# A change to a kernel

A Trainium2 kernel in Tile for eight cores. Each change is traced through the code before it is run; then its result is given, and at the end why.

## The inputs

From the reference program:

~~~python
kernel_name = 'mk_conv_preact_d2_conv_nhwc1024_r4_c8eeff'
~~~

The reference program's inputs, by name, type and shape, before any split over the cores:

~~~text
x: bfloat16 [32, 16, 16, 256]
L0_conv_Wq: bfloat16 [256, 256]
L0_conv_Wk: bfloat16 [256, 256]
L0_conv_Wv: bfloat16 [256, 256]
L0_conv_bv: bfloat16 [256]
L0_conv_Wo: bfloat16 [256, 256]
L0_conv_bo: bfloat16 [256]
L0_conv_logit_scale: bfloat16 [16, 1, 1]
L0_conv_cpb_w1: bfloat16 [128, 2]
L0_conv_cpb_b1: bfloat16 [128]
L0_conv_cpb_w2: bfloat16 [16, 128]
L1_conv_w_qkv0: bfloat16 [256, 768]
L1_conv_w_out0: bfloat16 [256, 256]
L1_conv_w_qkv1: bfloat16 [256, 768]
L1_conv_w_out1: bfloat16 [256, 256]
~~~

## The kernel

This version passes the check below.

~~~python
import math
from contextlib import ExitStack
import numpy as np
import ml_dtypes
from concourse.kernels.custom_comms.operand import get_peer_info
from concourse.libnrt import ArmIdentity
from concourse import mybir
import concourse.bass as bass
F32 = mybir.dt.float32
BF = mybir.dt.bfloat16
AF = mybir.ActivationFunctionType
ALU = mybir.AluOpType
NI = 4
SKEW = 3
P2P = (2, 3)
NODE = 128
PAS = {a.logical: a.pa for a in (ArmIdentity(i, n=NODE) for i in range(NODE))}
SAFE = 4.0
def input_shard_spec():
    return {"x": (("core_a", "core_b", "hbm"), None, None, None)}
def _consts():
    p = np.arange(128)
    cols = {}
    parts = []
    n = 0
    def add(name, a):
        nonlocal n
        full = np.zeros((128, a.shape[1]), np.float32)
        full[: a.shape[0]] = a
        cols[name] = (n, a.shape[1])
        n += a.shape[1]
        parts.append(full)
    q = np.arange(128)
    w, r, c = q // 64, (q // 8) % 8, q % 8
    src = r * 16 + (8 * w + c + 4) % 16
    P1 = np.zeros((128, 128))
    P1[src, q] = 1
    add("P1", P1)
    add("ident", np.eye(128))
    add("P2", P1.T)
    ss = np.zeros((128, 2, 32))
    for ch in range(2):
        for j in range(32):
            ss[:, ch, j] = (j % 16) == ch * 8 + p // 16
    add("ss", ss.reshape(128, 64))
    bd = ((p[:, None] % 32) // 16 == np.arange(32)[None, :] // 16) / 16.0
    add("bd", bd)
    vm = np.zeros((128, 2, 256))
    for s in range(2):
        vm[:, s, :] = (((p // 16) % 2) == s)[:, None]
    add("vm", vm.reshape(128, 512))
    m = np.zeros((16, 16), np.int32)
    cnt = 0
    for hs in ((0, -8), (-8, -4), (-4, None)):
        for ws in ((0, -8), (-8, -4), (-4, None)):
            m[hs[0] : hs[1], ws[0] : ws[1]] = cnt
            cnt += 1
    m = m.reshape(2, 8, 2, 8).transpose(0, 2, 1, 3).reshape(2, 2, 64)
    wm = np.zeros((2, 64, 2, 64))
    for t in range(2):
        for ww in range(2):
            wm[ww, :, t, :] = m[t, ww][:, None] == m[t, ww][None, :]
    add("wm", wm.reshape(128, 128))
    bi = np.zeros((64, 2, 2, 128))
    hc = p // 16
    for ch in range(2):
        for par in range(2):
            for j in range(32):
                bi[j, ch, par] = (hc + ch * 8 == j % 16) & (hc % 2 == par)
        for j in range(16):
            bi[32 + j, ch, 0] = hc + ch * 8 == j
    add("bi", bi.reshape(64, 512))
    add("one2", np.ones((2, 128)))
    qd = ((q // 8) % 8 // 4) * 2 + (q % 8) // 4
    ga = np.zeros((128, 128))
    for g in range(4):
        for ww in range(2):
            ga[32 * g + 8 * ww] = w == ww
            for k in range(4):
                ga[32 * g + 8 * ww + 1 + k] = (w == ww) & (qd == k)
    add("ga", ga)
    cb = np.concatenate(parts, 1).astype(ml_dtypes.bfloat16)
    grp = (p[:, None] // 8 == p[None, :] // 8).astype(np.float32)
    G = grp / 8.0
    v = np.arange(7, -8, -1, dtype=np.float32) / 7 * 8.0
    f = np.sign(v) * np.log2(np.abs(v) + 1.0) / 3.0
    f = np.broadcast_to(f, (128, 15))
    mk = np.zeros((128, 4))
    for k in range(2):
        mk[:, k] = (p // 16) % 2 == k
        mk[:, 2 + k] = (p // 32) % 2 == k
    cf = np.concatenate([G, mk], 1).astype(np.float32)
    f = np.array(f, np.float32)
    pen = np.zeros((128, 2, 4, 64))
    qd = qd[:64]
    for t in range(2):
        for ww in range(2):
            for k in range(4):
                ok = wm[ww, np.argmax(qd == k), t, :]
                for g in range(4):
                    pen[32 * g + 8 * ww + 1 + k, t] = (ok - 1) * 4096.0
    pen = pen.reshape(128, 512).astype(ml_dtypes.bfloat16)
    return cb, cols, cf, pen, f
def kernel(tc, ins, outs):
    nc = tc.nc
    out = outs[0]
    x = ins["x"]
    cb_np, cols, cf_np, pen_np, f_np = _consts()
    cb_d = nc.inline_tensor(cb_np, name="cb_tab")
    cf_d = nc.inline_tensor(cf_np, name="cf_tab")
    f_d = nc.inline_tensor(f_np, name="f_tab")
    pen_d = nc.inline_tensor(pen_np, name="pen_tab")
    with ExitStack() as es:
        const = es.enter_context(tc.sbuf_pool(name="const", bufs=1))
        big = es.enter_context(tc.sbuf_pool(name="big", bufs=1))
        wk = es.enter_context(tc.sbuf_pool(name="wk", bufs=1))
        sm = es.enter_context(tc.sbuf_pool(name="sm", bufs=8))
        ps = es.enter_context(tc.psum_pool(name="ps", bufs=4))
        pS = es.enter_context(tc.psum_pool(name="pS", bufs=1))
        x_sb = const.tile([128, NI, 2, 256], BF, name="x_sb")
        cb = const.tile([128, cb_np.shape[1]], BF, name="cb")
        cf = const.tile([128, cf_np.shape[1]], F32, name="cf")
        w4 = const.tile([128, 4, 2, 256], BF, name="w4")
        xf = x.rearrange("b h w c -> (h w) b c")
        def ld_x(eng, dst, b0, b1, part):
            if part == 0:
                eng.dma_start(out=dst[:, b0:b1, 0, :], in_=xf[64:192, b0:b1])
            elif part == 1:
                eng.dma_start(out=dst[0:64, b0:b1, 1, :], in_=xf[192:256, b0:b1])
            else:
                eng.dma_start(out=dst[64:128, b0:b1, 1, :], in_=xf[0:64, b0:b1])
        def ld_w(eng, dst, i):
            nm_ = ["Wq", "Wk", "Wv", "Wo"][i]
            eng.dma_start(out=dst[:, i, :, :], in_=ins["L0_conv_" + nm_].rearrange("(a p) i -> p a i", p=128))
        def ld_small(engs, small):
            ls, w1, b1, w2, f15 = small
            engs[0].dma_start(out=w1[:], in_=ins["L0_conv_cpb_w1"][:, :])
            engs[1].dma_start(out=b1[:], in_=ins["L0_conv_cpb_b1"].rearrange("(p o) -> p o", o=1))
            engs[0].dma_start(out=f15[:], in_=f_d[:, :])
            engs[2].dma_start(out=ls[0:16, :], in_=ins["L0_conv_logit_scale"].rearrange("h a b -> h (a b)"))
            engs[3].dma_start(out=w2[:], in_=ins["L0_conv_cpb_w2"][:, :])
        def small_tiles(pool, tag):
            return [
                pool.tile([p, n], dt, name=nm_, tag=nm_ if tag is None else f"{tag}{nm_}")
                for p, n, nm_, dt in (
                    (16, 1, "ls", BF),
                    (128, 2, "w1", BF),
                    (128, 1, "b1", BF),
                    (16, 128, "w2", BF),
                    (128, 15, "f15", F32),
                )
            ]
        tc.mark_branch_hint_location("row_maxima", "LikelyTaken", [mybir.EngineType.PE])
        small = small_tiles(const, None)
        lsr = const.tile([1, 16], BF, name="lsr")
        bv = const.tile([128, 2], BF, name="bv")
        bo = const.tile([1, 256], BF, name="bo")
        nc.sync.dma_start(out=lsr[:], in_=ins["L0_conv_logit_scale"].rearrange("h a b -> (a b) h"))
        nc.scalar.dma_start(out=cb[:, 0:256], in_=cb_d[:, 0:256])
        ld_x(nc.sync, x_sb, 0, 1, 0)
        ld_x(nc.scalar, x_sb, 0, 1, 1)
        ld_x(nc.sync, x_sb, 0, 1, 2)
        nc.scalar.preload_act_table_set("natural_log_exp_and_others")
        ld_small([nc.gpsimd, nc.gpsimd, nc.gpsimd, nc.gpsimd], small)
        nc.gpsimd.dma_start(out=cf[:], in_=cf_d[:, :])
        ld_w(nc.sync, w4, 0)
        ld_w(nc.scalar, w4, 1)
        for i in range(3):
            ld_x(nc.sync, x_sb, 1, 2, i)
        ld_w(nc.scalar, w4, 2)
        nc.sync.dma_start(out=cb[:, 256:], in_=cb_d[:, 256:])
        for i in range(3):
            ld_x(nc.sync, x_sb, 2, NI, i)
        ld_w(nc.sync, w4, 3)
        nc.gpsimd.dma_start(out=bv[:], in_=ins["L0_conv_bv"].rearrange("(c p) -> p c", p=128))
        nc.gpsimd.dma_start(out=bo[:], in_=ins["L0_conv_bo"].rearrange("(o c) -> o c", o=1))
        wqkv = const.tile([128, 2, 2, 768], BF, name="wqkv")
        wout = const.tile([128, 2, 2, 256], BF, name="wout")
        for i in range(2):
            nc.sync.dma_start(out=wqkv[:, i, :, :], in_=ins[f"L1_conv_w_qkv{i}"].rearrange("(k p) o -> p k o", p=128))
        for i in range(2):
            nc.sync.dma_start(out=wout[:, i, :, :], in_=ins[f"L1_conv_w_out{i}"].rearrange("(k p) o -> p k o", p=128))
        class K:
            pass
        def views(cb, cf, x, w4, small):
            def C(name):
                o, n = cols[name]
                return cb[:, o : o + n]
            K.ident, K.P1, K.P2, K.bd, K.one2, K.ga = C("ident"), C("P1"), C("P2"), C("bd"), C("one2"), C("ga")
            K.ssm = C("ss").rearrange("p (c j) -> p c j", c=2)
            K.vm = C("vm").rearrange("p (s c) -> p s c", s=2)
            K.wm = C("wm").rearrange("p (t n) -> p t n", t=2)
            K.bi = C("bi").rearrange("p (c a n) -> p c a n", c=2, a=2)
            K.G1, K.mq = cf[:, 0:128], cf[:, 130:132]
            K.x, K.w4 = x, w4
            K.ls, K.w1, K.b1, K.w2, K.f15 = small
        wz = const.tile([128, 512], BF, name="wz")
        nc.vector.memset(wz[:], 0.0)
        pw = ps.tile([128, 512], F32, name="pw", tag="mm")
        for i in range(5):
            nc.tensor.matmul(pw[:], wz[:, 0:128], wz[:], start=True, stop=True)
        epsb = const.tile([128, 1], F32, name="epsb")
        nc.vector.memset(epsb[:], 1e-5)
        c40 = const.tile([128, 1], F32, name="c40")
        nc.vector.memset(c40[:], 40.0)
        marks = {}
        m8 = const.tile([128, 1], F32, name="m8")
        nc.vector.memset(m8[:], -8.0)
        lsf = const.tile([64, 1], F32, name="lsf")
        nc.vector.memset(lsf[:], 8.0 * math.log(2.0))
        nm = const.tile([128, NI, 512], BF, name="nm")
        nc.vector.memset(nm[:], 0.0)
        lmax = const.tile([1, 1], F32, name="lmax")
        nc.vector.tensor_reduce(lmax[:], lsr[:], axis=mybir.AxisListType.X, op=ALU.max)
        flag = const.tile([1, 1], mybir.dt.int32, name="flag")
        nc.vector.tensor_scalar(flag[:], lmax[:], SAFE, None, op0=ALU.is_gt)
        wT = const.tile([128, 2, 4, 256], BF, name="wT")
        def weight_T(i):
            pt = ps.tile([128, 2, 256], BF, name="pt", tag="mm")
            for k in range(2):
                for a in range(2):
                    nc.tensor.transpose(pt[:, k, a * 128 : (a + 1) * 128], K.w4[:, i, a, k * 128 : (k + 1) * 128], K.ident)
            if i % 2:
                nc.scalar.copy(wT[:, :, i, :], pt[:])
            else:
                nc.vector.tensor_copy(wT[:, :, i, :], pt[:])
        E = const.tile([128, 4, 2, 4, 64], BF, name="E")
        th = const.tile([128, 16, 64], F32, name="th")
        def log_scale():
            nc.vector.tensor_scalar(
                lsf[0:16, :], K.ls[:], math.log(100.0), 8.0 * math.log(2.0), op0=ALU.min, op1=ALU.add
            )
        def setup_sigma(loop=False):
            w1f = const.tile([128, 3], F32, name="w1f", tag="w1f")
            nc.vector.tensor_copy(w1f[:, 0:2], K.w1[:])
            nc.vector.tensor_copy(w1f[:, 2:3], K.b1[:])
            pre = const.tile([128, 15, 15], F32, name="pre", tag="pre")
            pre2 = const.tile([128, 15, 15], F32, name="pre2", tag="pre2")
            nc.vector.tensor_scalar(
                pre[:], K.f15[:].unsqueeze(2).to_broadcast([128, 15, 15]), w1f[:, 0:1], w1f[:, 2:3], op0=ALU.mult, op1=ALU.add
            )
            nc.vector.scalar_tensor_tensor(
                pre2[:], K.f15[:].unsqueeze(1).to_broadcast([128, 15, 15]), w1f[:, 1:2], pre[:], op0=ALU.mult, op1=ALU.add
            )
            hT = const.tile([128, 8, 15, 8], BF, name="hT", tag="hT")
            for cn in range(8):
                if cn % 2:
                    nc.scalar.activation(hT[:, cn], pre2[:, :, 7 - cn : 15 - cn], AF.Relu)
                else:
                    nc.vector.tensor_scalar_max(hT[:, cn], pre2[:, :, 7 - cn : 15 - cn], 0.0)
            w2p = ps.tile([128, 16], BF, name="w2p", tag="mm")
            nc.tensor.transpose(w2p[:], K.w2[:], K.ident[0:16, 0:16])
            w2T = const.tile([128, 16], BF, name="w2T", tag="w2T")
            nc.vector.tensor_copy(w2T[:], w2p[:])
            yield
            thv = th[:].rearrange("p (g c a) n -> p c g a n", g=4, c=2)
            if loop:
                with tc.For_i(0, 8, 1) as rn:
                    hs = wk.tile([128, 8, 8, 8], BF, name="hs", tag="B1")
                    nc.vector.tensor_copy(hs[:], hT[:, :, bass.ds(7 - rn, 8), :])
                    pb = ps.tile([128, 8, 16], F32, name="pb", tag="mm")
                    for cn in range(8):
                        for w in range(2):
                            nc.tensor.matmul(
                                pb[w * 64 : w * 64 + 64, cn, :],
                                hs[:, cn].rearrange("p a b -> p (a b)"),
                                w2T[:],
                                start=True,
                                stop=True,
                            )
                    for c in range(2):
                        nc.vector.tensor_scalar(
                            thv[:, c, :, :, bass.ds(rn * 8, 8)],
                            pb[:].rearrange("p n (c g a) -> p c g a n", c=2, g=4)[:, c],
                            -40.0,
                            40.0,
                            op0=ALU.max,
                            op1=ALU.add,
                        )
            for half in range(0 if loop else 2):
                pb = ps.tile([128, 32, 16], F32, name="pb", tag="mm")
                for nn in range(32):
                    n = half * 32 + nn
                    rn, cn = n // 8, n % 8
                    lt = hT[:, cn, 7 - rn : 15 - rn, :].rearrange("p a b -> p (a b)")
                    for w in range(2):
                        marks["pb"] = nc.tensor.matmul(pb[w * 64 : w * 64 + 64, nn, :], lt, w2T[:], start=True, stop=True)
                for c in range(2):
                    nc.scalar.activation(
                        thv[:, c, :, :, half * 32 : half * 32 + 32],
                        pb[:].rearrange("p n (c g a) -> p c g a n", c=2, g=4)[:, c],
                        AF.Relu,
                        bias=c40[:],
                    )
            yield
            yield
            yield
            with ExitStack() as order:
                if not loop:
                    order.enter_context(tc.issue_after(marks["a"].ins))
                for hv in [slice(0, 16)] if loop else [slice(0, 8), slice(8, 16)]:
                    thf = th[:, hv].rearrange("p h n -> p (h n)")
                    nc.scalar.activation(thf, thf, AF.Exp, scale=-1.0, bias=c40[:])
                    nc.scalar.activation(thf, thf, AF.Ln, bias=1.0)
                    nc.scalar.activation(thf, thf, AF.Exp, scale=-1.0)
        def setup_E():
            yield from setup_sigma()
            e0 = const.tile([128, 4, 4, 64], BF, name="e0")
            for hv in (slice(0, 2), slice(2, 4)):
                nc.scalar.activation(
                    e0[:, hv].rearrange("p g c n -> p (g c n)"),
                    th[:, hv.start * 4 : hv.stop * 4].rearrange("p h n -> p (h n)"),
                    AF.Exp,
                    scale=16.0,
                    bias=m8[:],
                )
                for g in range(hv.start, hv.stop):
                    for t in range(2):
                        nc.gpsimd.tensor_tensor(
                            E[:, g, t], e0[:, g], K.wm[:, t].unsqueeze(1).to_broadcast([128, 4, 64]), op=ALU.mult
                        )
            yield
        xc = const.tile([128, NI, 2, 256], F32, name="xc")
        def setup_c():
            bvb = const.tile([128, 2, 128], BF, name="bvb")
            nc.gpsimd.tensor_copy(bvb[:], bv[:].unsqueeze(2).to_broadcast([128, 2, 128]))
            cp = ps.tile([128, 256], F32, name="cp", tag="mm")
            for k in range(2):
                nc.tensor.matmul(cp[:], bvb[:, k, :], wT[:, k, 3, :], start=(k == 0), stop=False)
            nc.tensor.matmul(cp[:], K.one2[0:1, :], bo[:], start=False, stop=True)
            cs = const.tile([128, 256], F32, name="cs")
            nc.scalar.copy(cs[:], cp[:])
            for i in range(NI):
                nc.gpsimd.tensor_add(xc[:, i], x_sb[:, i], cs[:].unsqueeze(1).to_broadcast([128, 2, 256]))
        vaug = [const.tile([128, 2, 16, 17], BF, name=f"vaug{i}") for i in range(NI)]
        every = big.tile([128, NI, 8, 512], BF, name="every")
        o_all = big.tile([128, NI, 2, 256], BF, name="o_all")
        def group_norm_T(src_tok, perm, b):
            pt = ps.tile([128, 2, 256], BF, name="pt2", tag="mm")
            for k in range(2):
                for t in range(2):
                    nc.tensor.transpose(
                        pt[:, k, t * 128 : (t + 1) * 128], src_tok[:, t, k * 128 : (k + 1) * 128], perm
                    )
            xT = wk.tile([128, 2, 256], BF, name="xT", tag=f"A{b}")
            nc.vector.tensor_copy(xT[:], pt[:])
            yield
            st = sm.tile([128, 2, 6], F32, name="st")
            ag = sm.tile([128, 2, 2], F32, name="ag")
            sv = sm.tile([128, 2, 1], F32, name="sv")
            for k in range(2):
                nc.vector.bn_stats(st[:, k], xT[:, k, :])
            for k in range(2):
                nc.vector.bn_aggr(ag[:, k], st[:, k])
            nc.vector.tensor_mul(sv[:], ag[:, :, 0:1], ag[:, :, 0:1])
            nc.vector.tensor_add(ag[:, :, 1:2], ag[:, :, 1:2], sv[:])
            gp = ps.tile([128, 2, 2], F32, name="gp", tag="mm")
            with ExitStack() as order:
                if "pb" in marks:
                    order.enter_context(tc.issue_after(marks.pop("pb").ins))
                nc.tensor.matmul(gp[:].rearrange("p a b -> p (a b)"), K.G1, ag[:].rearrange("p a b -> p (a b)"), start=True, stop=True)
            yield
            mm = sm.tile([128, 2], F32, name="mm_")
            m2 = sm.tile([128, 2], F32, name="m2")
            a = sm.tile([128, 2], F32, name="a")
            nc.scalar.copy(mm[:], gp[:, :, 0])
            nc.scalar.square(m2[:], gp[:, :, 0])
            nc.vector.tensor_sub(m2[:], gp[:, :, 1], m2[:])
            nc.scalar.activation(m2[:], m2[:], AF.Ln, bias=epsb[:])
            marks["a"] = nc.scalar.activation(a[:], m2[:], AF.Exp, scale=-0.5)
            xn = wk.tile([128, 2, 256], BF, name="xn", tag=f"B{b}")
            for k in range(2):
                nc.vector.tensor_scalar(
                    xn[:, k, :], xT[:, k, :], mm[:, k : k + 1], a[:, k : k + 1], op0=ALU.subtract, op1=ALU.mult
                )
            yield
            return xn
        def values(b, xn):
            va = vaug[b]
            pv = ps.tile([128, 2, 256], F32, name="pv", tag="mm")
            for t in range(2):
                for k in range(2):
                    nc.tensor.matmul(
                        pv[:, t, :], xn[:, k, t * 128 : (t + 1) * 128], wT[:, k, 2, :], start=(k == 0), stop=(k == 1)
                    )
            nc.scalar.copy(va[:, :, :, 0:16], pv[:].rearrange("p t (h e) -> p t h e", h=16))
        def front(b, with_v, xi):
            xn = yield from group_norm_T(xi, K.P1, b)
            qk = wk.tile([128, 2, 2, 256], BF, name="qk", tag=f"F{b}")
            for i in range(2):
                pq = ps.tile([128, 2, 256], F32, name="pq", tag="mm")
                for mch in range(2):
                    for k in range(2):
                        nc.tensor.matmul(
                            pq[:, mch, :], wT[:, k, i, mch * 128 : (mch + 1) * 128], xn[:, k, :], start=(k == 0), stop=(k == 1)
                        )
                nc.scalar.copy(qk[:, i], pq[:])
            sq = wk.tile([128, 2, 2, 256], BF, name="sq", tag=f"G{b}")
            for i in range(2):
                (nc.gpsimd if with_v and b else nc.vector).tensor_mul(sq[:, i], qk[:, i], qk[:, i])
            yield
            if with_v:
                values(b, xn)
                yield
            if b == 0 and with_v:
                log_scale()
            pss = ps.tile([64, 256], F32, name="pss", tag="mm")
            for i in range(2):
                for k in range(2):
                    nc.tensor.matmul(pss[i * 32 : i * 32 + 32, :], K.ssm[:, k, :], sq[:, i, k, :], start=(k == 0), stop=(k == 1))
            r = wk.tile([64, 256], BF, name="r", tag=f"R{b}")
            rl = wk.tile([64, 256], F32, name="rl", tag=f"D{b}")
            nc.vector.tensor_scalar_max(rl[:], pss[:], 1e-24)
            nc.scalar.activation(rl[:], rl[:], AF.Ln, scale=65536.0)
            nc.scalar.activation(r[:], rl[:], AF.Exp, scale=-0.5, bias=lsf[:])
            yield
            qh = wk.tile([128, 2, 2, 256], BF, name="qh", tag=f"G{b}")
            kh = wk.tile([128, 2, 256], BF, name="kh", tag=f"C{b}")
            prk = ps.tile([128, 2, 256], F32, name="prk", tag="mm")
            for c in range(2):
                nc.tensor.matmul(prk[:, c, :], K.bi[32:48, c, 0, :], r[32:48, :], start=True, stop=True, tile_position=(32, 0))
            nc.vector.tensor_mul(kh[:], qk[:, 1], prk[:])
            for c in range(2):
                prq = ps.tile([128, 2, 256], F32, name="prq", tag="mm")
                for a in range(2):
                    nc.tensor.matmul(prq[:, a, :], K.bi[0:16, c, a, :], r[0:16, :], start=True, stop=True, tile_position=(0, 0))
                nc.vector.tensor_mul(qh[:, c], qk[:, 0, c, :].unsqueeze(1).to_broadcast([128, 2, 256]), prq[:])
            yield
            S = [pS.tile([128, 2, 2, 2, 64], F32, name=f"S{g}") for g in range(4)]
            if with_v:
                for g in range(4):
                    nc.tensor.matmul(
                        S[g][:].rearrange("p t c a n -> p (t c a n)"),
                        K.ga[g * 32 : g * 32 + 32, :],
                        nm[g * 32 : g * 32 + 32, b, :],
                        start=True,
                        stop=False,
                        tile_position=(g * 32, 0),
                    )
            for c in range(2):
                for t in range(2):
                    for w in range(2):
                        o = t * 128 + w * 64
                        for g in range(4):
                            last = nc.tensor.matmul(
                                S[g][w * 64 : w * 64 + 64, t, c],
                                kh[g * 32 : g * 32 + 32, c, o : o + 64],
                                qh[g * 32 : g * 32 + 32, c, :, o : o + 64],
                                start=not with_v,
                                stop=not with_v or c + t == 2,
                                tile_position=(g * 32, w * 64),
                            )
            if with_v and b == 0:
                marks["S"] = last
            yield
            return S
        def layer0(b):
            S = yield from front(b, True, K.x[:, b])
            va = vaug[b]
            pe = wk.tile([128, 4, 512], BF, name="pe", tag=f"I{b}")
            P = wk.tile([128, 4, 2, 2, 2, 64], BF, name="P", tag=f"H{b}")
            for g in range(4):
                nc.scalar.activation(pe[:, g], S[g][:].rearrange("p t c a n -> p (t c a n)"), AF.Exp)
                nc.vector.tensor_mul(
                    P[:, g].rearrange("p t c a n -> p (t c a n)"), pe[:, g], E[:, g].rearrange("p t c n -> p (t c n)")
                )
            yield
            osb = wk.tile([128, 2, 256], BF, name="osb", tag=f"A{b}")
            for t in range(2):
                po = ps.tile([128, 16, 17], F32, name="po", tag="mm")
                for g in range(4):
                    for c in range(2):
                        for a in range(2):
                            h = c * 8 + g * 2 + a
                            for w in range(2):
                                sl = slice(w * 64, w * 64 + 64)
                                nc.tensor.matmul(
                                    po[sl, h, :],
                                    P[sl, g, t, c, a, :],
                                    va[sl, t, h, :],
                                    start=True,
                                    stop=True,
                                    tile_position=(w * 64, w * 64),
                                )
                rec = sm.tile([128, 16, 1], F32, name="rec")
                nc.vector.reciprocal(rec[:], po[:, :, 16:17])
                nc.vector.tensor_mul(
                    osb[:, t, :].rearrange("p (h e) -> p h e", h=16), po[:, :, 0:16], rec[:].to_broadcast([128, 16, 16])
                )
            yield
            pT = ps.tile([128, 2, 256], BF, name="pT", tag="mm")
            for t in range(2):
                for k in range(2):
                    nc.tensor.transpose(pT[:, k, t * 128 : (t + 1) * 128], osb[:, t, k * 128 : (k + 1) * 128], K.P2)
            oT = wk.tile([128, 2, 256], BF, name="oT", tag=f"B{b}")
            nc.vector.tensor_copy(oT[:], pT[:])
            yield
            pz = ps.tile([128, 2, 256], F32, name="pz", tag="mm")
            for t in range(2):
                for k in range(2):
                    nc.tensor.matmul(
                        pz[:, t, :], oT[:, k, t * 128 : (t + 1) * 128], wT[:, k, 3, :], start=(k == 0), stop=(k == 1)
                    )
            x1 = wk.tile([128, 2, 256], BF, name="x1", tag=f"J{b}")
            nc.vector.tensor_add(x1[:], pz[:], xc[:, b])
            yield
            return x1
        def layer1(b, x1):
            xr = yield from group_norm_T(x1, K.ident, b)
            xcl = wk.tile([128, 2, 256], BF, name="xcl", tag=f"C{b}")
            nc.gpsimd.tensor_copy(
                xcl[:].rearrange("p k (j i) -> p k j i", j=16), xr[:].rearrange("p k (i j) -> p k j i", j=16)
            )
            order = [(1, xr), (0, xcl)]
            qm = wk.tile([128, 2, 4, 256], BF, name="qm", tag=f"F{b}")
            kv = wk.tile([128, 2, 2, 512], BF, name="kv", tag=f"G{b}")
            km = wk.tile([128, 2, 2, 8, 2, 32], BF, name="km", tag=f"I{b}")
            for br, xn in order:
                for t in range(2):
                    pk = ps.tile([128, 512], F32, name="pk", tag="mm")
                    for k in range(2):
                        nc.tensor.matmul(
                            pk[:], xn[:, k, t * 128 : (t + 1) * 128], wqkv[:, br, k, 256:768], start=(k == 0), stop=(k == 1)
                        )
                    nc.scalar.copy(kv[:, br, t, :], pk[:])
                    nc.gpsimd.tensor_mul(
                        km[:, br, t],
                        kv[:, br, t, 0:256].rearrange("p (h e) -> p h e", h=8).unsqueeze(2).to_broadcast([128, 8, 2, 32]),
                        K.vm[:, :, 0:32].unsqueeze(1).to_broadcast([128, 8, 2, 32]),
                    )
                yield
                for hh in range(2):
                    pq = ps.tile([128, 2, 256], F32, name="pq1", tag="mm")
                    for hq in range(2):
                        for k in range(2):
                            nc.tensor.matmul(
                                pq[:, hq, :], wq2[:, br, k, hh * 2 + hq, :], xn[:, k, :], start=(k == 0), stop=(k == 1)
                            )
                    for s in range(2):
                        nc.scalar.activation(
                            qm[:, br, hh * 2 : hh * 2 + 2].rearrange("p h (i s j) -> p h i s j", s=2, j=16)[:, :, :, s, :],
                            pq[:].rearrange("p h (i s j) -> p h i s j", s=2, j=16)[:, :, :, s, :],
                            AF.Copy,
                            scale=K.mq[:, s : s + 1],
                        )
                yield
            M = [pS.tile([128, 2, 2, 4, 32], F32, name=f"M{g}", tag=f"S{g}") for g in range(4)]
            for br, xn in order:
                for t in range(2):
                    for hq in range(4):
                        for hp in range(2):
                            h = hq * 2 + hp
                            for g in range(4):
                                sl = slice(g * 32, g * 32 + 32)
                                nc.tensor.matmul(
                                    M[g][hp * 64 : hp * 64 + 64, br, t, hq],
                                    km[sl, br, t, h].rearrange("p s e -> p (s e)"),
                                    kv[sl, br, t, 256 + h * 32 : 288 + h * 32],
                                    start=True,
                                    stop=True,
                                    tile_position=(g * 32, hp * 64),
                                )
                yield
            Ms = wk.tile([128, 4, 2, 2, 4, 32], BF, name="Ms", tag=f"H{b}")
            for g in range(4):
                nc.vector.tensor_mul(
                    Ms[:, g].rearrange("p b t c e -> p (b t c) e"),
                    M[g][:].rearrange("p b t c e -> p (b t c) e"),
                    K.bd.unsqueeze(1).to_broadcast([128, 16, 32]),
                )
            yield
            oTs = [None, None]
            for br, xn in order:
                pO = ps.tile([128, 2, 256], F32, name="pO", tag="mm")
                for g in range(4):
                    for t in range(2):
                        o = t * 128 + g * 32
                        for hq in range(4):
                            for hp in range(2):
                                cg = (hq % 2) * 2 + hp
                                sl = slice(hp * 64, hp * 64 + 64)
                                nc.tensor.matmul(
                                    pO[cg * 32 : cg * 32 + 32, hq // 2, o : o + 32],
                                    Ms[sl, g, br, t, hq, :],
                                    qm[sl, br, hq, o : o + 32],
                                    start=True,
                                    stop=True,
                                    tile_position=(hp * 64, cg * 32),
                                )
                oT = wk.tile([128, 2, 256], BF, name=f"oT1_{br}", tag=f"{'DA'[br]}{b}")
                if br == 0:
                    nc.scalar.copy(
                        oT[:].rearrange("p k (i j) -> p k i j", j=16), pO[:].rearrange("p k (j i) -> p k i j", j=16)
                    )
                else:
                    nc.scalar.copy(oT[:], pO[:])
                oTs[br] = oT
                yield
            py = ps.tile([128, 2, 256], F32, name="py", tag="mm")
            for t in range(2):
                for j, (br, k) in enumerate([(1, 0), (1, 1), (0, 0), (0, 1)]):
                    nc.tensor.matmul(
                        py[:, t, :], oTs[br][:, k, t * 128 : (t + 1) * 128], wout[:, br, k, :], start=(j == 0), stop=(j == 3)
                    )
                if b == NI - 1:
                    nc.vector.tensor_add(o_all[:, b, t], py[:, t], x1[:, t])
            if b < NI - 1:
                nc.vector.tensor_add(o_all[:, b], py[:], x1[:])
        def run(gen):
            while True:
                try:
                    next(gen)
                except StopIteration as e:
                    return e.value
        def row_maxima():
            cb_g = wk.tile([128, cb_np.shape[1]], BF, name="cb_g", tag="G2")
            cf_g = wk.tile([128, cf_np.shape[1]], F32, name="cf_g", tag="A2")
            x_g = wk.tile([128, NI, 2, 256], BF, name="x_g", tag="H2")
            w4_g = wk.tile([128, 2, 2, 256], BF, name="w4_g", tag="I2")
            sm_g = small_tiles(wk, "g")
            nc.sync.dma_start(out=cb_g[:], in_=cb_d[:, :])
            nc.sync.dma_start(out=cf_g[:], in_=cf_d[:, :])
            for i in range(3):
                ld_x(nc.sync, x_g, 0, NI, i)
            for i in range(2):
                ld_w(nc.sync, w4_g, i)
            ld_small([nc.sync] * 4, sm_g)
            views(cb_g, cf_g, x_g, w4_g, sm_g)
            for i in range(2):
                weight_T(i)
            run(setup_sigma(True))
            log_scale()
            pen = wk.tile([128, 512], BF, name="pen", tag="D1")
            nc.sync.dma_start(out=pen[:], in_=pen_d[:, :])
            LB = [wk.tile([128, 4, 4, 64], F32, name=f"LB{t}", tag=f"{'GH'[t]}1") for t in range(2)]
            wmb = wk.tile([128, 2, 64], F32, name="wmb", tag="J1")
            nc.vector.tensor_scalar(wmb[:], K.wm, 30000.0, -30008.0, op0=ALU.mult, op1=ALU.add)
            for t in range(2):
                for g in range(4):
                    nc.vector.scalar_tensor_tensor(
                        LB[t][:, g],
                        th[:, g * 4 : g * 4 + 4, :],
                        16.0,
                        wmb[:, t].unsqueeze(1).to_broadcast([128, 4, 64]),
                        op0=ALU.mult,
                        op1=ALU.add,
                    )
            mxz = wk.tile([128, 4, 128], BF, name="mxz", tag="F1")
            nc.vector.memset(mxz[:], 0.0)
            with tc.For_i(0, NI, 1) as b:
                xi = wk.tile([128, 2, 256], BF, name="xi", tag="J2")
                nc.vector.tensor_copy(xi[:].unsqueeze(1), x_g[:, bass.ds(b, 1)])
                S = run(front(0, False, xi))
                for g in range(4):
                    tb = wk.tile([128, 2, 4, 64], BF, name="tb", tag="A1")
                    for t in range(2):
                        nc.vector.tensor_add(tb[:, t], S[g][:, t].rearrange("p c a n -> p (c a) n"), LB[t][:, g])
                    pm = ps.tile([128, 4, 128], BF, name="pm", tag="mm")
                    for tc_ in range(4):
                        nc.tensor.transpose(
                            pm[:, tc_, :],
                            tb[:].rearrange("p t (c a) n -> p (t c) (a n)", c=2)[:, tc_, :],
                            K.ident,
                        )
                    for w in range(2):
                        nc.vector.tensor_reduce(
                            mxz[:, :, 32 * g + 8 * w : 32 * g + 8 * w + 1],
                            pm[:, :, w * 64 : w * 64 + 64],
                            axis=mybir.AxisListType.X,
                            op=ALU.max,
                        )
                pn = ps.tile([128, 4, 128], F32, name="pn", tag="mm")
                for tc_ in range(4):
                    nc.tensor.matmul(pn[:, tc_, :], mxz[:, tc_, :], K.ident, start=True, stop=True)
                nc.vector.tensor_sub(
                    nm[:, bass.ds(b, 1), :], pen[:].unsqueeze(1), pn[:].rearrange("p a n -> p (a n)").unsqueeze(1)
                )
        ov = out.rearrange("(r b) h w c -> b (h w) r c", b=NI)
        def image(b):
            x1 = yield from layer0(b)
            yield from layer1(b, x1)
            stores = [[(slice(64, 192), slice(0, 128))], [(slice(192, 256), slice(0, 64)), (slice(0, 64), slice(64, 128))]]
            ev = every[:, b].rearrange("p r (t c) -> p t r c", t=2)
            parts = [slice(0, 256), slice(256, 512)] if b == NI - 1 else [slice(0, 512)]
            sems = cc.sems[b : b + len(parts)]
            oc = o_all[:, b].rearrange("p t c -> p (t c)")
            if b in P2P:
                for arm in tc.SwitchCoreId([mybir.EngineType.Pool], n=NODE):
                    rank = arm.logical % 8
                    home = get_peer_info(arm.pa, PAS[arm.logical - rank])
                    for part, sem in zip(parts, sems):
                        cc.remote_dma(
                            every[:, b, rank, part],
                            oc[:, part],
                            remote_sem=sem,
                            pid=home.peer_pid,
                            routing_id=home.peer_routing_id,
                            dma_engine_mask=home.peer_dma_mask,
                        )
                    if rank == 0:
                        senders = [PAS[arm.logical + r] for r in range(8)]
                        inc = sum(bin(get_peer_info(pa, arm.pa).peer_dma_mask).count("1") for pa in senders)
                        for part, sem in zip(parts, sems):
                            cc.wait_inc(sem, inc, acquire=[every[:, b, :, part]])
            else:
                inc = cc.remote_dma_broadcast_einops(every[:, b], oc, remote_sem=sems[0], repeat="R p f -> S p R f")
                cc.wait_inc(sems[0], inc, acquire=[every[:, b]])
            for t in range(2):
                for rows, p in stores[t]:
                    nc.sync.dma_start(out=ov[b, rows], in_=ev[p, t])
            yield
        wq2 = const.tile([128, 2, 2, 4, 128], BF, name="wq2")
        def setup_q():
            for i in range(2):
                for k in range(2):
                    nc.gpsimd.tensor_copy(
                        wq2[:, i, k].rearrange("p c (h s e) -> p (c h) s e", h=2, s=2),
                        wqkv[:, i, k, 0:256].rearrange("p (h e) -> p h e", h=8).unsqueeze(2).to_broadcast([128, 8, 2, 32]),
                    )
        def setup():
            e = setup_E()
            next(e)
            weight_T(0)
            weight_T(1)
            weight_T(2)
            yield
            yield from e
            setup_q()
        def late_setup():
            with tc.issue_after(marks["S"].ins):
                weight_T(3)
                setup_c()
            yield
        big_scale = nc.values_load(flag[0:1, 0:1], min_val=0, max_val=1)
        with tc.If(big_scale > 0, preferred_fallthrough_block=True, label="row_maxima"):
            row_maxima()
        tc.no_sync_barrier()
        views(cb, cf, x_sb, w4, small)
        for i in range(2):
            pw = ps.tile([128, 512], F32, name="pw", tag="mm")
            nc.tensor.matmul(pw[:], wz[:, 0:128], wz[:], start=True, stop=True)
        for v in vaug:
            nc.gpsimd.memset(v[:], 1.0)
        for b in P2P:
            nc.gpsimd.memset(every[:, b], 0.0)
        with tc.collective(replica_groups=[list(range(8))], shared_outs=[every[:]], sems=NI + 1) as cc:
            first = setup()
            next(first)
            gens = [(0, image(0)), (0, first), (8, late_setup())] + [(b * SKEW, image(b)) for b in range(1, NI)]
            tick = 0
            while gens:
                for st, g in list(gens):
                    if tick >= st:
                        try:
                            next(g)
                        except StopIteration:
                            gens.remove((st, g))
                tick += 1
~~~

## The check

Each version is built for the chip and then run in the instruction-level simulator with its race detector on. The run must end, and the outputs must be finite and agree with the reference within bounds. A version can fail by a data race, a semaphore race, a deadlock, NaN or inf, wrong values, a read of memory that it has not written, or a refusal by the build. The simulator fills memory that was never written with NaN and refuses most reads of bytes that still belong to an earlier tile. Tile gives a tile its slot at its first write; tiles of one tag take their slots in the order in which the code first writes them, while other ready work may be reordered; a deadlock over slots is found when the kernel is built.

## Change 1, to the kernel above

~~~diff
--- before.py
+++ after.py
@@ -11,7 +11,7 @@
 AF = mybir.ActivationFunctionType
 ALU = mybir.AluOpType
 NI = 4
-SKEW = 3
+START = (0, 2, 6, 8)
 P2P = (2, 3)
 NODE = 128
 PAS = {a.logical: a.pa for a in (ArmIdentity(i, n=NODE) for i in range(NODE))}
@@ -741,12 +741,10 @@
             nc.tensor.matmul(pw[:], wz[:, 0:128], wz[:], start=True, stop=True)
         for v in vaug:
             nc.gpsimd.memset(v[:], 1.0)
-        for b in P2P:
-            nc.gpsimd.memset(every[:, b], 0.0)
         with tc.collective(replica_groups=[list(range(8))], shared_outs=[every[:]], sems=NI + 1) as cc:
             first = setup()
             next(first)
-            gens = [(0, image(0)), (0, first), (8, late_setup())] + [(b * SKEW, image(b)) for b in range(1, NI)]
+            gens = [(0, image(0)), (0, first), (8, late_setup())] + [(START[b], image(b)) for b in range(1, NI)]
             tick = 0
             while gens:
                 for st, g in list(gens):
~~~

### Trace

1. Hunks.
 - Hunk 1: `SKEW = 3` becomes `START = (0, 2, 6, 8)`.
 - Hunk 2a: the two `nc.gpsimd.memset(every[:, b], 0.0)` for b = 2, 3 go. They covered `every[:, 2:4]`, [128, 2, 8, 512] BF.
 - Hunk 2b: `gens` uses `START[b]`, so images 1, 2, 3 start at ticks 2, 6, 8 instead of 3, 6, 9. This touches the order of the pS tags S0..S3, the ps tag "mm" and `marks`.

2. Name check. `START[b]` is indexed for b in 1..3 and has four entries. No other printed line uses `SKEW`. This closes.

3. `marks`, run by hand. `next(first)` runs `setup_sigma` to its first yield, then `weight_T(0..2)`.
 - Tick 0: image 0 does `xT`; `first` sets `marks["pb"]`.
 - Tick 1: image 0 pops "pb" at `gp`.
 - Tick 2: image 0 sets `marks["a"]`; `first` takes its last bare yield; image 1 now starts with its transposes.
 - Tick 3: `first` reads `marks["a"].ins`, still image 0's, because image 1 reaches its own at tick 4. Image 1's `gp` finds no "pb" key.
 - Tick 7: image 0 sets `marks["S"]`; tick 8: `late_setup` reads it.
 Every key exists before its use.

4. Setup data against the earlier image 1. `E` is written at tick 3 and image 1 reads it at tick 10. `xc` and `wT[:, :, 3]` come from tick 8; image 0 reads `xc` at tick 11, image 1 at tick 13. `wq2` is written at tick 4 and first read at tick 16. Writers precede readers in the code, so Tile has the dependencies.

5. Do two images hold S0..S3 at once, with bufs=1? An image writes S at start+7 and reads it at start+8; it writes M at start+19 and reads it at start+20.
 - S: 7/8, 9/10, 13/14, 15/16 for images 0 to 3.
 - M: 19/20, 21/22, 25/26, 27/28.
 Each reader is traced before the next first write, so no cycle over these slots arises.

6. Tag "mm", four slots, one 2 KiB bank or less each. Only `gp` crosses a yield: written at start+1 and start+13, read one tick later. Writes fall at 1, 3, 7, 9 and 13, 15, 19, 21, so one `gp` is held at a time. Three slots stay for tiles consumed in their own segment. The wk tags that the images use carry `{b}` and keep their order inside an image. The new schedule gives no failure.

7. Semaphores. `cc.sems[b : b + len(parts)]` gives image 0 sem 0, image 1 sem 1, image 2 sem 2, image 3 sems 3 and 4. Neither the slices nor the increments changed, and communication stays in image order at ticks 23, 25, 29, 31.

8. Who writes `every[:, 2]` and `every[:, 3]` now? Images 0 and 1 use `remote_dma_broadcast_einops(every[:, b], ...)`, which fills those images on the receiving cores. Images 2 and 3 use `cc.remote_dma(every[:, b, rank, part], ...)` with `home = get_peer_info(arm.pa, PAS[arm.logical - rank])`: the target is rank 0 of the group. All eight senders, rank 0 included, deliver to rank 0. On ranks 1..7 no bytes of `every[:, 2:4]` arrive. `if rank == 0:` also confines `wait_inc` to rank 0.

9. Do ranks 1..7 read those bytes? The stores `nc.sync.dma_start(out=ov[b, rows], in_=ev[p, t])` stand outside the switch and the `if b in P2P` branch, so every core runs them. For b = 2 and t = 0, rank 3 reads `every[:, 2, :, 0:256]`, all 128 partitions and eight ranks. Its only local writer was the removed memset. `big` serves only `every` and `o_all`, at bufs=1, so no other printed tile supplies the bytes. The read therefore meets never-written memory, filled with NaN, on seven cores.

10. Could a line excuse this? With the memset those cores stored zeros for images 2 and 3 and passed, so their output there is evidently not compared with the reference. The read itself still happens, and the check names a read of unwritten memory as a failure. How the simulator labels it, as the read or as NaN in the stored output, is not printed.

11. Neighbours of the removed memsets on GpSimd: the `vaug` memsets and later tensor operations do not use `every`. How `tc.collective` treats `shared_outs=[every[:]]` before a local write is not printed, and nothing rests on it.

12. Weighing: the new start ticks should be harmless. The missing memsets leave a certain read of unwritten SBUF on ranks 1..7 at image 2's first store. The forecast is a failure through that read, with NaN in the output as the alternative label.

Verdict before the run: it reads memory that it has not written, or goes out of bounds (chance of passing: 12 in 100).

### Result

The version read memory that it had not written, or went out of bounds.

~~~text
concourse.bass_interp.WorkerFailure: Worker process crashed during simulation: 2 (exit code 1), 4 (exit code 1), 5 (exit code 1), 8 (exit code 1)
Worker 2 raised RuntimeError: Attempt to read data for sbuf tensor every_186 (id: 36) accessed memory that's uninitialized
(The other workers' errors are in this exception's `raised`, and on stderr.)
~~~

## Trying a fix

Steps 8 and 9 found this: `every_186` (id 36) is the tile `every`, and the uninitialized read that worker 2 reports is the unconditional store from it. Workers 4, 5 and 8 are listed without their own messages. The removed memset loop has to return.

~~~diff
--- before.py
+++ after.py
@@ -742,4 +742,6 @@
         for v in vaug:
             nc.gpsimd.memset(v[:], 1.0)
+        for b in P2P:
+            nc.gpsimd.memset(every[:, b], 0.0)
         with tc.collective(replica_groups=[list(range(8))], shared_outs=[every[:]], sems=NI + 1) as cc:
             first = setup()
~~~

The loop writes all of `every[:, 2]` and `every[:, 3]` on every core before the collective opens, as in the passing kernel, so each store there reads written bytes. It adds no tile and no semaphore count. The remaining risk is the untested `START = (0, 2, 6, 8)`, whose fault the read could have hidden; the `S` tags, the `mm` slots and the keys of `marks` all appear in a workable order, so passing is likely. Chance of passing: 91 in 100.

The patched version passed the check.

The run confirms that writing `every[:, 2]` and `every[:, 3]` before the collective closes the uninitialized read, and that `START = (0, 2, 6, 8)` passes beside it; the patched version was not run on a chip. The patch cures the fault and gives up the removal of the two memsets, while the new start ticks stay. It adds no order that the passing kernel lacked. The run does not show how ranks 1 to 7 are compared.

## Why change 1 failed

The check's stated rule decides the case: a version can fail by a read of memory that it has not written. Before the change, the two memsets gave the unconditional stores bytes to read on ranks 1 to 7.

No printed line of the failing version writes those bytes on a chip either, so the stores there would carry leftover bytes. Whether that harms is unclear: zeros pass on those cores, but the output comparison is not printed.

The trace in hindsight. The forecast was right. Steps 8 and 9 decided it. Two counts are false, though the forecast did not rest on them. Step 5 has M read at start+20, but the `yield` inside `for br, xn in order:` spreads M's matmuls over start+19 and start+20, so `Ms` reads M at start+21. At ticks 21 and 27 that read shares a tick with the next image's first write of M; the earlier image stands first in `gens`, so step 5's conclusion holds. The sends of step 7 then fall at ticks 24, 26, 30 and 32, not 23, 25, 29 and 31, still in image order. The first writes recount as stated: S at ticks 7, 9, 13, 15 and M at 19, 21, 25, 27.

The result settles the label left open in step 10: the read itself is reported. It does not show all seven cores of step 9, for four crashed workers are listed and the error of one is given. Step 10 inferred that those cores' outputs are not compared; this is not settled by the runs. The patched version keeps the `START` ticks and passed, which bears out step 12's view that they are harmless to this check.

To carry over. When a change drops a zero fill from a buffer filled by remote sends, list which ranks those sends reach, and check that every core which later reads the buffer still has a writer for each byte.
